# A change to a kernel

A Trainium2 kernel in raw Bass. Each change is traced through the code before it is run; then its result is given, and at the end why.

## The inputs

From the reference program:

~~~python
kernel_name = 'mk_seq_preln_d1_jaxref_r8_3473b1'
~~~

The reference program's inputs, by name, type and shape:

~~~text
L0_attn_tokens: float32 [16, 256, 128]
L0_attn_Wqg: float32 [128, 1280]
L0_attn_Wkv: float32 [128, 1280]
L0_attn_Wout: float32 [1024, 128]
L0_ffn_gate_kernel: float32 [128, 16]
L0_ffn_gate_bias: float32 [16]
L0_ffn_w_gate: float32 [16, 128, 64]
L0_ffn_w_up: float32 [16, 128, 64]
L0_ffn_w_down: float32 [16, 64, 128]
L0_ffn_sw_gate: float32 [128, 128]
L0_ffn_sw_up: float32 [128, 128]
L0_ffn_sw_down: float32 [128, 128]
~~~

## The kernel

This version passes the check below. Parts that the changes do not touch are left out, as marked.

~~~python
from contextlib import ExitStack
import concourse.bass as bass
from concourse import mybir
F32 = mybir.dt.float32
F32R = mybir.dt.float32r
I32 = mybir.dt.int32
ALU = mybir.AluOpType
ACT = mybir.ActivationFunctionType
AX = mybir.AxisListType
P = 128
EPS_LN = 1e-5
INV_EPS = 1e12
MIN_NORM2 = 1e-24
RSQRT_MAGIC = 1597463007.0
SCALE = 2.5
SENTINEL = -2.0e38
def kernel_body(nc, tokens, Wqg, Wkv, Wout, gate_kernel, gate_bias,
                               w_gate, w_up, w_down, sw_gate, sw_up, sw_down, out):
    B, N, D = tokens.shape
    E, _, M = w_gate.shape
    T = N // P
    DV = 64
    H = Wout.shape[0] // DV
    DK = Wqg.shape[1] // H - DV
    NP = H // 2
    EC = E // 2
    FC = EC + 1
    NG = 4
    EG = E // NG
    TOP_K = 4
    HK = H * DK
    HV = H * DV
    SLOTS = NP
    assert D == P and T == 2 and DK == 16 and 2 * M == P and 2 * DV == P and H == E == 16 and FC == 9
    SKIP = ("-", "skip", 0)
    FILL = [
# ... lines 37 to 39 left out
        [("P", "g", 2), ("F", "gu", 5), ("F", "cT", 0), ("F", "gu", 6), ("O", "rT", 0)],
        [("O", "rB", 0), ("O", "rB", 1), ("F", "gu", 7), ("O", "rB", 2), ("L", "xT", 0), ("O", "rB", 3), ("P", "g", 3),
         ("F", "gu", 8)],
        [("O", "y", 0), ("L", "v", 0), ("O", "y", 1), ("F", "cB", 0)],
        [("L", "v", 1), ("L", "qk", 0), ("F", "cB", 1), ("L", "v", 2), SKIP],
        [("L", "qk", 1), ("F", "cB", 2), ("L", "v", 3), ("F", "cB", 3), ("O", "x2T", 0), SKIP],
    ]
    ORDER = [job for slot in FILL for job in slot]
    assert len(FILL) == SLOTS and len(ORDER) % 4 == 0
    OFFSET = {"L": 2, "P": 1, "N": 1, "A": 0, "O": -1, "F": -2, "D": -3}
    JOBS = {"xT": 1, "qk": 2, "v": 4, "g": 4, "ones": 1, "nT": 1, "rT": 1, "rB": 4, "y": 2,
            "x2T": 1, "lg": 1, "gu": FC, "cT": 1, "cB": 4, "y2": 2}
    def stages(s):
        on = {k for k, d in OFFSET.items() if k != "N" and 0 <= s + d < B}
        return on | {"N"} if on & {"P", "O"} else on
    FIRST_STEP, LAST_STEP = -2, B + 2
    with ExitStack() as ctx:
        def sb(name, shape, dt=F32):
            return ctx.enter_context(nc.sbuf_tensor(name, shape, dt))
        def sem(name):
            return ctx.enter_context(nc.semaphore(name))
        wqk = [sb(f"wqk_{k}", [P, 2 * HK], F32R) for k in ("hi", "lo")]
        wv = [sb(f"wv_{k}", [P, HV], F32R) for k in ("hi", "lo")]
        wg = [sb(f"wg_{k}", [P, HV], F32R) for k in ("hi", "lo")]
# ... lines 64 to 69 left out
        ident = sb("ident", [P, P])
        ones32 = sb("ones32", [P, 2, 32])
        pick = sb("pick", [P, 3 * H])
        head16 = sb("head16", [P, 32])
        sel = sb("sel", [P, NP, P], F32R)
        lower = sb("lower", [P, NG, NG])
        RAW = 2 * (HK + HV) + 2 * FC * P
        big = sb("big", [P, max(RAW, 3 * NP * N)])
# ... lines 78 to 88 left out
        qk_rows = [nc.dram_tensor(f"qk_rows{q}", [2 * 2 * NP * 2 * DK, N], F32, kind="Internal").ap() for q in range(2)]
# ... lines 90 to 96 left out
        selraw = sq[:, 0:NP * P].rearrange("p (c n) -> p c n", n=P)
# ... lines 98 to 104 left out
        o_sb = sb("o_sb", [P, T, D])
        def norm_tiles(name, n):
            return {k: sb(f"{name}_{k}", [P, n]) for k in ("m", "y", "t")}
        st1, mv1 = sb("st1", [P, T, 6]), sb("mv1", [P, T, 2])
        st2, mv2 = sb("st2", [P, T, 6]), sb("mv2", [P, T, 2])
        minus_half = sb("minus_half", [P, 1])
        var1, rstd1 = sb("var1", [P, T]), sb("rstd1", [P, T])
        var2, rstd2 = sb("var2", [P, T]), sb("rstd2", [P, T])
        NS = T * H
# ... lines 114 to 126 left out
        EB = E + 8
# ... lines 128 to 132 left out
        carrier, carrier2 = sb("carrier", [P, 1]), sb("carrier2", [1, 1])
        ps_s = [ctx.enter_context(nc.psum_tensor(f"ps_s{k}", [P, 512], F32)) for k in range(2)]
        ps_a = [ctx.enter_context(nc.psum_tensor(f"ps_a{k}", [P, 512], F32)) for k in range(2)]
        ps_f = [ctx.enter_context(nc.psum_tensor(f"ps_f{k}", [P, 512], F32)) for k in range(4)]
        bank = {job[1:]: ps_f[n % 4] for n, job in enumerate(ORDER) if job != SKIP}
        x_loaded, x_back = ([sem(f"{name}{q}") for q in range(2)] for name in ("x_loaded", "x_back"))
        w_loaded = [sem(f"w_loaded{k}") for k in range(3)]
        c_loaded = sem("c_loaded")
        out_stored = sem("out_stored")
        consts_pool, consts_dve = sem("consts_pool"), sem("consts_dve")
        w_hi, w_lo = sem("w_hi"), sem("w_lo")
        done = {k: sem(f"{k}_done") for k in JOBS}
        read = {k: sem(f"{k}_read") for k in JOBS}
# ... lines 146 to 148 left out
        ln1_ready, xh_ready, rstd1_ready, rstd2_ready = sem("ln1_ready"), sem("xh_ready"), sem("rstd1_ready"), sem("rstd2_ready")
# ... lines 150 to 159 left out
        def run_flat(step):
            for s in range(FIRST_STEP, LAST_STEP + 1):
                step(s, s % 2, stages(s), s)
        def wait(eng, semaphore, value):
            if not isinstance(value, int) or value > 0:
                eng.wait_ge(semaphore, value)
        def broadcast(ap, shape, at):
            return ap.unsqueeze(at).broadcast_to(shape)
        QK_LOADS = 12 * 16
        def squares_at(j):
            return sq[:, (j % 2) * 512:(j % 2 + 1) * 512]
        @block.sync
        def _(sp):
            def load_x(b, q):
                sp.dma_start(x_in[q][:], tokens[b].rearrange("(t p) d -> p t d", p=P)).then_inc(x_loaded[q], 16)
            load_x(0, 0)
            sp.dma_start(big[:, 0:HK + HV], Wqg).then_inc(w_loaded[0], 16)
            sp.dma_start(big[:, HK + HV:2 * (HK + HV)], Wkv).then_inc(w_loaded[0], 16)
            load_x(1, 1)
            base = raw_experts
            for w, sw in ((w_gate, sw_gate), (w_up, sw_up)):
                k = 1 if w is w_gate else 2
                sp.dma_start(big[:, base:base + E * M].rearrange("p (e m) -> p e m", m=M),
                             w.rearrange("e h m -> h e m")).then_inc(w_loaded[k], 16)
                sp.dma_start(big[:, base + E * M:base + FC * P], sw).then_inc(w_loaded[k], 16)
                base += FC * P
            sp.dma_start(wout[:], Wout.rearrange("(c p) n -> p c n", p=P)).then_inc(c_loaded, 16)
            sp.dma_start(wdown[:, 0:EC, :], w_down.rearrange("(c e) m h -> (e m) c h", e=2)).then_inc(c_loaded, 16)
            sp.dma_start(wdown[:, EC, :], sw_down).then_inc(c_loaded, 16)
            sp.dma_start(wroute[:], gate_kernel).then_inc(c_loaded, 16)
            sp.dma_start(bias[:], gate_bias.rearrange("(a e) -> a e", a=1).broadcast_to([P, E])).then_inc(c_loaded, 16)
            def store_qk(b, q):
                wait(sp, qk_loaded[q], (b - q) * (QK_LOADS // 2))
                rows = qk_rows[q].rearrange("(l p) n -> p l n", p=P)
                sp.dma_start(rows, qk_parts[:].rearrange("p l a c n -> p (l a c) n").bitcast(F32))\
                  .then_inc(qk_stored[q], 16)
            def load_qk(q):
                rows = qk_rows[q].rearrange("(l a k e d) n -> l a e d k n", l=2, a=2, e=2, d=DK)
                both = qk_rows[q].rearrange("(l m e d) n -> l e d m n", l=2, e=2, d=DK)
                for e in range(2):
                    for slot in range(4):
                        at = 64 * e + DK * slot
                        dst = qkt[q][at:at + DK, :, :, :].bitcast(F32)
                        lq, lk = slot // 2, slot % 2
                        if lq == lk:
                            sp.dma_start(dst.rearrange("p a k n -> p (a k) n"), both[lq, e]).then_inc(qk_loaded[q], 16)
                        else:
                            sp.dma_start(dst[:, 0], rows[lq, 0, e]).then_inc(qk_loaded[q], 16)
                            sp.dma_start(dst[:, 1], rows[lk, 1, e]).then_inc(qk_loaded[q], 16)
            def step(s, q, on, at):
                if "A" in on:
                    wait(sp, read["y"], 2 * (s - 1))
                    sp.dma_start(x_res[q][:], tokens[s].rearrange("(t p) d -> p t d", p=P)).then_inc(x_back[q], 16)
                if "L" in on:
                    b = s + 2
                    if b + 2 < B:
                        sp.wait_ge(ln1_ready, b + 1)
                        load_x(b + 2, q)
                    sp.wait_ge(read["qk"], 2 * b + 2)
                    store_qk(b, q)
                    sp.wait_ge(qk_stored[q], (b - q) * 8 + 16)
                    wait(sp, scores_done, 16 * (b - 1))
                    load_qk(q)
                if "D" in on:
                    sp.wait_ge(read["y2"], (s - 2) * 2)
                    sp.dma_start(out[s - 3].rearrange("(t p) d -> p t d", p=P), o_sb[:])\
                      .then_inc(out_stored, 16)
            for s in range(FIRST_STEP, LAST_STEP + 1):
                step(s, s % 2, stages(s), s)
            sp.wait_ge(out_stored, 16 * B)
        @block.gpsimd
        def _(pool):
            n = [0]
            def built(ins):
                n[0] += 1
                ins.then_inc(consts_pool, 1)
                pool.wait_ge(consts_pool, n[0])
            built(pool.memset(minus_half[:], -0.5))
            built(pool.memset(ident[:], 0.0))
            built(pool.affine_select(out=ident[:], in_=ident[:], compare_op=ALU.not_equal, fill=1.0, base=0,
                                     pattern=[[-1, P]], channel_multiplier=1))
            built(pool.memset(selraw, 0.0))
            for part in range(2):
                view = selraw.rearrange("k c (e m) -> k c e m", e=2)
                built(pool.affine_select(out=view, in_=view, compare_op=ALU.not_equal, fill=1.0, base=-H * part,
                                         pattern=[[-2, NP], [-1, 2], [0, DV]], channel_multiplier=1))
            built(pool.memset(pick[:], 0.0))
            view = pick[:, 0:H].rearrange("p (a j e) -> p a j e", j=4, e=2)
            built(pool.affine_select(out=view, in_=view, compare_op=ALU.not_equal, fill=1.0, base=0,
                                     pattern=[[-2, 2], [-32, 4], [-1, 2]], channel_multiplier=1))
            view = pick[:, H:3 * H].rearrange("p (c j) -> p c j", j=8)
            built(pool.affine_select(out=view, in_=view, compare_op=ALU.not_equal, fill=1.0, base=-8,
                                     pattern=[[-32, 4], [-1, 8]], channel_multiplier=1))
            built(pool.memset(head16[:], 1.0))
            built(pool.affine_select(out=head16[:], in_=head16[:], compare_op=ALU.is_ge, fill=0.0, base=8 * DK,
                                     pattern=[[-DK, 32]], channel_multiplier=1))
            built(pool.affine_select(out=head16[:], in_=head16[:], compare_op=ALU.is_ge, fill=0.0, base=DK - 1 - 8 * DK,
                                     pattern=[[DK, 32]], channel_multiplier=-1))
            def root(dst, src, ready):
                pool.tensor_tensor(dst[:], src[:], minus_half[:].broadcast_to([P, T]), ALU.pow).then_inc(ready, 1)
            def step(s, q, on, at):
                for k in range(SLOTS):
                    if "A" in on:
                        for h in (2 * k, 2 * k + 1):
                            wait(pool, values_done, 8 * s + (h - 4) // 2 + 1)
                            pool.wait_ge(relu_done, 16 * s + h + 1)
                            pool.tensor_tensor(p[h % 4][:], r[h % 2][:], r[h % 2][:], ALU.mult).then_inc(probs_done, 1)
                    if k == 1 and "L" in on:
                        pool.wait_ge(ch_l, 3 * (s + 3))
                        root(rstd1, var1, rstd1_ready)
                    if k == 6 and "O" in on:
                        pool.wait_ge(ch_n, 3 * s)
                        root(rstd2, var2, rstd2_ready)
                    if "P" in on:
                        b = s + 1
                        if k in (4, 5, 6, 7):
                            t, half = divmod(k - 4, 2)
                            pool.wait_ge(vs_ready, b + 1)
                            pool.wait_ge(read["v"], 4 * b + k - 3)
                            view = v[b % 3][:, t, half * 512:(half + 1) * 512].rearrange("p (h d) -> p h d", d=DV)
                            scale = vs[:, t, half * NP:(half + 1) * NP]
                            pool.tensor_tensor(view, view, broadcast(scale, [P, NP, DV], 2), ALU.mult)\
                                .then_inc(v_normed, 1)
            run_flat(step)
        @block.tensor
        def _(pe):
            pe.wait_ge(consts_pool, 12)
            pe.wait_ge(consts_dve, 2)
            weights = {"qk": 2, "v": 3, "g": 4, "gu": 6, "lg": 7, "y": 7, "y2": 7}
            def three(dst, stat, mov):
                pe.matmul(dst, stat[0], mov[0], start=True, stop=False)
                pe.matmul(dst, stat[0], mov[1], start=False, stop=False)
                return pe.matmul(dst, stat[1], mov[0], start=False, stop=True)
            def filler(stage, kind, j, s, q, on, at):
# ... lines 294 to 297 left out
                if at < 3 and kind in weights:
                    pe.wait_ge(w_lo, weights[kind])
                tok = [slice(t * P, (t + 1) * P) for t in range(T)]
                if kind == "xT":
                    pe.wait_ge(ln1_ready, b + 1)
                    for t in range(T):
                        last = pe.transpose(ps[:, tok[t]], xn[:, t, :], ident[:])
                elif kind == "qk":
                    for c in range(2):
                        cols = slice(j * HK + c * P, j * HK + (c + 1) * P)
                        last = three(ps[:, c * N:(c + 1) * N], (wqk[0][:, cols], wqk[1][:, cols]), (xh[xb][:], xl[xb][:]))
                elif kind == "v":
                    if j == 0:
                        pe.wait_ge(xh_ready, b + 1)
                        pe.wait_ge(read["xT"], b + 1)
                    half = slice((j % 2) * 512, (j % 2 + 1) * 512)
                    last = three(ps[:, :], (xh[xb][:, tok[j // 2]], xl[xb][:, tok[j // 2]]), (wv[0][:, half], wv[1][:, half]))
                elif kind == "g":
# ... lines 316 to 360 left out
                elif kind == "gu":
                    if j == 0:
                        pe.wait_ge(read["x2T"], b + 1)
                    cols = slice(j * P, (j + 1) * P)
                    three(ps[:, 0:N], (weg[0][:, cols], weg[1][:, cols]), (x2h[:], x2l[:]))
                    last = three(ps[:, N:2 * N], (weu[0][:, cols], weu[1][:, cols]), (x2h[:], x2l[:]))
                else:
                    pe.wait_ge(read["cB"], 4 * b + 4)
                    for c in range(FC):
                        last = pe.matmul(ps[:, 0:D], it[:, c, tok[j]], wdown[:, c, :],
                                         start=(c == 0), stop=(c == FC - 1))
                last.then_inc(done[kind], 1)
            def wait_for_bank(n, s, at):
                m, d = n - 4, 0
                while True:
                    if m < 0:
                        m, d = m + len(ORDER), d - 1
                    stage, kind, j = ORDER[m]
                    if stage in stages(at + d):
                        break
                    if at + d < FIRST_STEP:
                        return
                    m -= 4
                wait(pe, read[kind], (s + d + OFFSET[stage]) * JOBS[kind] + j + 1)
# ... lines 385 to 395 left out
                        if t == T - 1:
                            last.then_inc(scores_done, 1)
            def step(s, q, on, at):
                n = 0
                for k in range(SLOTS):
                    for stage, kind, j in FILL[k]:
                        if stage in on:
                            wait_for_bank(n, s, at)
                            filler(stage, kind, j, s, q, on, at)
                        n += 1
                    if k < SLOTS - 1:
                        if "A" in on:
                            scores(s, q, k + 1)
                    elif "A" in stages(at + 1):
                        scores(s + 1, 1 - q, 0)
                    if "A" in on:
                        wait(pe, aw_done, 8 * s + k - 1)
                        if k == 0:
                            pe.wait_ge(v_normed, 4 * s + 4)
                        for t in range(T):
                            for e in range(2):
                                h = 2 * k + e
                                if t == 0:
                                    pe.wait_ge(probs_done, 16 * s + h + 1)
                                last = pe.matmul(ps_a[k % 2][64 * e:64 * e + 64, 0:N],
                                                 v[s % 3][:, t, h * DV:(h + 1) * DV], p[h % 4][:, t * N:(t + 1) * N],
                                                 start=(t == 0), stop=(t == T - 1))
                        last.then_inc(values_done, 1)
            run_flat(step)
        @block.scalar
        def _(act):
            act.wait_ge(consts_pool, 3)
            act.activation(carrier2[:], ident[0:1, 0:1], ACT.Silu)
            act.wait_ge(w_loaded[0], 32)
            gq = big[:, 0:HK + HV].rearrange("p (h c) -> p h c", h=H)
            kv = big[:, HK + HV:2 * (HK + HV)].rearrange("p (h c) -> p h c", h=H)
            base = raw_experts
            def heads(w, c):
                return w.rearrange("p (h c) -> p h c", c=c)
            act.activation(heads(wqk[0][:, 0:HK], DK), gq[:, :, 0:DK], ACT.Copy).then_inc(w_hi, 1)
            act.activation(heads(wqk[0][:, HK:2 * HK], DK), kv[:, :, 0:DK], ACT.Copy).then_inc(w_hi, 1)
            act.activation(heads(wv[0][:], DV), kv[:, :, DK:], ACT.Copy).then_inc(w_hi, 1)
            act.activation(heads(wg[0][:], DV), gq[:, :, DK:], ACT.Copy).then_inc(w_hi, 1)
            act.wait_ge(consts_dve, 2)
            def expert_weights():
                act.wait_ge(w_loaded[1], 32)
                act.activation(weg[0][:], big[:, base:base + FC * P], ACT.Copy).then_inc(w_hi, 1)
                act.wait_ge(w_loaded[2], 32)
                act.activation(weu[0][:], big[:, base + FC * P:base + 2 * FC * P], ACT.Copy).then_inc(w_hi, 1)
            def gates(j, s, q):
                b = s + 1
                dst = wt[1 - q][:, 2 * j:2 * j + 2, :]
                act.wait_ge(read["g"], 4 * b + j + 1)
                act.activation(dst, dst, ACT.Tanh).then_inc(gate_ready, 1)
            def evacuate(stage, kind, j, s, q):
                b = s + OFFSET[stage]
                pq = 1 - q
                ps = bank[(kind, j)]
                count = b * JOBS[kind] + j + 1
                if kind == "xT":
                    wait(act, done["g"], 4 * (b - 1))
                    act.wait_ge(done[kind], count)
                    act.activation(xh[q][:], ps[:, 0:N], ACT.Copy).then_inc(xh_ready, 1)
                elif kind == "qk":
                    wait(act, qk_stored[pq], (b - pq) * 8 + 8)
                    act.wait_ge(done[kind], count)
                    whole = ps[:].rearrange("p (c n) -> p c n", n=N)
                    act.activation(qk_parts[:, 0, j, :, :], whole, ACT.Copy)
                    wait(act, done["ones"], b)
                    act.activation(qk_sq[:, j, :, :], whole, ACT.Square).then_inc(qk_squared, 1)
                elif kind == "v":
                    if j == 0:
                        wait(act, values_done, 8 * (b - 2))
                    act.wait_ge(done[kind], count)
                    act.activation(v[b % 3][:, j // 2, (j % 2) * 512:(j % 2 + 1) * 512], ps[:], ACT.Copy)
                    wait(act, sums_done, 4 * b + j - 1)
                    act.activation(squares_at(j), ps[:], ACT.Square).then_inc(read[kind], 1)
                elif kind == "g":
                    if j == 0:
                        wait(act, aw_done, 8 * (b - 1))
                    act.wait_ge(done[kind], count)
                    dst = wt[pq][:, 2 * j:2 * j + 2, :]
                    act.activation(dst, ps[:].rearrange("p (c n) -> p c n", n=N), ACT.Silu).then_inc(read[kind], 1)
                elif kind == "ones":
                    act.wait_ge(done[kind], count)
                    act.activation(n2row[:], ps[:, 0:N], ACT.Copy).then_inc(read[kind], 1)
                elif kind in ("rT", "cT"):
                    spread, uses = (rt, "rB") if kind == "rT" else (ct, "cB")
                    wait(act, done[uses], 4 * b)
                    act.wait_ge(done[kind], count)
                    act.activation(spread[0:2 * H, :], ps[0:2 * H, 0:N], ACT.Copy).then_inc(read[kind], 1)
                elif kind == "x2T":
                    wait(act, done["gu"], FC * b)
                    act.wait_ge(done[kind], count)
                    act.activation(x2t, ps[:, 0:N], ACT.Copy)
                    act.activation(x2h[:], ps[:, 0:N], ACT.Copy).then_inc(x2h_ready, 1)
                elif kind == "lg":
                    act.wait_ge(done[kind], count)
                    act.activation(th[:], ps[:, 0:T * E], ACT.Tanh, scale=0.5).then_inc(read[kind], 1)
                elif kind == "gu":
                    if j == 0:
                        wait(act, done["y2"], 2 * b)
                    act.wait_ge(done[kind], count)
                    act.activation(it[:, j, :], ps[:, 0:N], ACT.Silu).then_inc(silu_done, 1)
            def step(s, q, on, at):
                for k in range(SLOTS):
                    if "A" in on:
                        for h in (2 * k, 2 * k + 1):
                            wait(act, probs_done, 16 * s + h - 1)
                            act.wait_ge(scores_done, 16 * s + h + 1)
                            act.activation(r[h % 2][:], ps_s[h % 2][:], ACT.Relu).then_inc(relu_done, 1)
                    if ("A" in on and k > 0) or ("O" in on and k == 0):
                        pair, b = (k - 1, s) if k > 0 else (NP - 1, s - 1)
                        if pair == 0:
                            wait(act, done["ones"], s + 2)
                            if at == 0:
                                act.wait_ge(w_lo, 4)
                        act.wait_ge(values_done, 8 * b + pair + 1)
                        act.activation(a2[:, pair, :], ps_a[pair % 2][:, 0:N], ACT.Square).then_inc(a2_done, 1)
                    for stage, kind, j in FILL[k]:
                        if stage in on:
                            evacuate(stage, kind, j, s, q)
                        if (kind, j) == ("gu", 4) and "O" in on:
                            act.wait_ge(n_ready, s)
                            act.activation(nn[:], nn[:], ACT.Tanh).then_inc(tanh_n, 1)
                    for stage, kind, j in FILL[k - 1] if k > 0 else ():
                        if kind == "g" and stage in on and at != -1:
                            gates(j, s, q)
                    if at == 0 and k == 5:
                        expert_weights()
                if at == -1:
                    for j in range(4):
                        gates(j, s, q)
            run_flat(step)
        @block.vector
        def _(dve):
            class Chain:
                def __init__(self, semaphore, per, b):
                    self.semaphore, self.per, self.b, self.n = semaphore, per, b, 0
                def __call__(self, ins, apart=False):
                    self.n += 1
                    assert self.n <= self.per
                    ins.then_inc(self.semaphore, 1)
                    dve.wait_ge(self.semaphore, self.b * self.per + self.n)
                    if apart:
                        dve.memset(carrier[:], 0.0)
                def end(self):
                    assert self.n == self.per, self.n
            def seed(link, tiles):
                m, y = tiles["m"][:], tiles["y"][:]
                link(dve.tensor_single_scalar(y.bitcast(I32), m.bitcast(I32), 1, ALU.logical_shift_right))
                link(dve.tensor_scalar(y.bitcast(I32), y.bitcast(I32), -1.0, RSQRT_MAGIC, ALU.mult, ALU.add))
            def newton(link, tiles):
                m, y, t = tiles["m"][:], tiles["y"][:], tiles["t"][:]
                link(dve.tensor_tensor(t, m, y, ALU.mult))
                link(dve.scalar_tensor_tensor(out=t, in0=t, scalar=-0.5, in1=y, op0=ALU.mult, op1=ALU.mult))
                link(dve.scalar_tensor_tensor(out=y, in0=t, scalar=1.5, in1=y, op0=ALU.add, op1=ALU.mult))
            NORM_OPS, P_OPS, O_OPS, F_OPS = 11, 2, 4, 17
            def row_stats(link, x, st, mv, var):
                for t in range(T):
                    last = dve.bn_stats(st[:, t, :], x[:, t, :])
                link(last, apart=True)
                for t in range(T):
                    last = dve.bn_aggr(mv[:, t, :], st[:, t, :])
                link(last)
                link(dve.tensor_scalar(var[:], mv[:, :, 1], EPS_LN, None, ALU.add))
            def normed_rows(x, mv, rstd, dst, ready):
                for t in range(T):
                    last = dve.tensor_scalar(dst[:, t, :], x[:, t, :], mv[:, t, 0:1],
                                             rstd[:, t:t + 1], ALU.subtract, ALU.mult)
                last.then_inc(ready, 1)
            n = [0]
            def built(ins):
                n[0] += 1
                ins.then_inc(consts_dve, 1)
                dve.wait_ge(consts_dve, n[0])
            dve.wait_ge(consts_pool, 12)
            dve.tensor_copy(sel[:], selraw)
            dve.memset(rt[:].bitcast(F32), 0.0)
            dve.memset(ct[:].bitcast(F32), 0.0)
            dve.memset(ones32[:], 0.0)
# ... lines 577 to 588 left out
            def rest(k, w, raw, c):
                dve.wait_ge(w_hi, k)
                lo, hi = w[1], w[0]
                if c:
                    lo, hi = lo.rearrange("p (h c) -> p h c", c=c), hi.rearrange("p (h c) -> p h c", c=c)
                dve.tensor_tensor(lo, raw, hi.bitcast(F32), ALU.subtract).then_inc(w_lo, 1)
            def projection_weights():
                rest(1, [w[:, 0:HK] for w in wqk], gq[:, :, 0:DK], DK)
                rest(2, [w[:, HK:2 * HK] for w in wqk], kv[:, :, 0:DK], DK)
                rest(3, [w[:] for w in wv], kv[:, :, DK:], DV)
                rest(4, [w[:] for w in wg], gq[:, :, DK:], DV)
            def expert_weights():
                rest(5, [w[:] for w in weg], big[:, base:base + FC * P], 0)
                rest(6, [w[:] for w in weu], big[:, base + FC * P:base + 2 * FC * P], 0)
                dve.wait_ge(c_loaded, 80)
                dve.tensor_scalar(bias[:], bias[:], 0.5, None, ALU.add).then_inc(w_lo, 1)
            def low_parts(j, b):
                dve.wait_ge(qk_squared, 2 * b + j + 1)
                dve.tensor_tensor(qk_parts[:, 1, j, :, :], bank[("qk", j)][:].rearrange("p (c n) -> p c n", n=N),
                                  qk_parts[:, 0, j, :, :].bitcast(F32), ALU.subtract).then_inc(read["qk"], 1)
            def sums(j, b):
                t, half = divmod(j, 2)
                dve.wait_ge(read["v"], 4 * b + j + 1)
                dve.tensor_reduce(ssv[:, t, half * NP:(half + 1) * NP],
                                  squares_at(j).rearrange("p (h d) -> p h d", d=DV), AX.X, ALU.add)\
                   .then_inc(sums_done, 1)
            def head_sums(P_on, O_on, s):
                dve.wait_ge(done["nT"], s + 2)
                sums = bank[("nT", 0)][:, 0:T * 3 * H].rearrange("p (t h) -> p t h", t=T)
                if O_on:
                    last = dve.tensor_copy(n2.rearrange("p (t h) -> p t h", t=T), sums[:, :, 0:H])
                if P_on:
                    last = dve.tensor_scalar(ssqk[:], sums[:, :, H:3 * H], MIN_NORM2, None, ALU.max)
                last.then_inc(read["nT"], 1)
            def norms_start(link, P_on, O_on, s):
                if P_on:
                    dve.wait_ge(sums_done, 4 * s + 8)
                dve.wait_ge(read["nT"], s + 2)
                seed(link, nt)
            def head_norms(link, b, c):
                c = c[:].rearrange("p t h -> p (t h)")
                link(dve.tensor_tensor(nn[:], n2, rn2, ALU.mult))
                dve.tensor_tensor(nn[:], nn[:], c, ALU.mult).then_inc(n_ready, 1)
                link(dve.scalar_tensor_tensor(out=bound[:], in0=c, scalar=INV_EPS, in1=rn2, op0=ALU.mult, op1=ALU.min))
                dve.wait_ge(n_ready, b + 1)
            def value_scales(link, b, c):
                link(dve.tensor_scalar(rnv, rnv, INV_EPS, None, ALU.min))
                dve.reciprocal(c[:], ssqk[:, :, 0:H])
                link(dve.reciprocal(rk2[:], ssqk[:, :, H:2 * H]))
                wait(dve, v_normed, 4 * b)
                dve.tensor_tensor(vs[:], rnv, rk2[:], ALU.mult).then_inc(vs_ready, 1)
            def head_scales(link, b):
                dve.wait_ge(tanh_n, b + 1)
                link(dve.tensor_tensor(nn[:], nn[:], bound[:], ALU.mult))
                split(link, rs, nn[:].rearrange("p (t h) -> p t h", t=T), r_ready)
            def split(link, dst, src, ready):
                link(dve.tensor_copy(split_hi[:], src))
                dve.tensor_copy(dst[:, :, 0, :], split_hi[:].bitcast(F32))
                dve.tensor_tensor(dst[:, :, 1, :], src, split_hi[:].bitcast(F32), ALU.subtract).then_inc(ready, 1)
            def route_scores(link, b):
                dve.wait_ge(read["lg"], b + 1)
                link(dve.scalar_tensor_tensor(out=sc[:].rearrange("p (t e) -> p t e", t=T),
                                              in0=th[:].rearrange("p (t e) -> p t e", t=T), scalar=0.5,
                                              in1=broadcast(bias[:], [P, T, E], 1), op0=ALU.mult, op1=ALU.add))
                s4 = sc[:].rearrange("p (g e) -> p g e", e=EG)
                dve.tensor_tensor(pairs[:, :, 0:3], s4[:, :, 0:3], s4[:, :, 1:4], ALU.add)
                dve.tensor_tensor(pairs[:, :, 3:5], s4[:, :, 0:2], s4[:, :, 2:4], ALU.add)
                link(dve.tensor_tensor(pairs[:, :, 5:6], s4[:, :, 0:1], s4[:, :, 3:4], ALU.add))
                link(dve.tensor_reduce(gsum[:], pairs[:], AX.X, ALU.max))
# ... lines 658 to 688 left out
            def step(s, q, on, at):
                pq = 1 - q
                O, F = "O" in on, "F" in on
# ... lines 692 to 696 left out
                def gate_up(cs):
                    for c in cs:
                        dve.wait_ge(silu_done, FC * fb + c + 1)
                        dve.tensor_tensor(it[:, c, :], bank[("gu", c)][:, N:2 * N], it[:, c, :], ALU.mult)\
                           .then_inc(read["gu"], 1)
                def scale_heads(js):
                    for j in js:
                        dve.wait_ge(done["rB"], 4 * b + j + 1)
                        dve.wait_ge(aw_done, 8 * b + 8)
                        part = aw[pq][:, 2 * j:2 * j + 2, :]
                        dve.tensor_tensor(part, bank[("rB", j)][:].rearrange("p (c n) -> p c n", n=N), part, ALU.mult)\
                           .then_inc(read["rB"], 1)
                def scale_hidden(js):
                    for j in js:
                        dve.wait_ge(read["gu"], FC * fb + 2 * j + 2)
                        dve.wait_ge(done["cB"], 4 * fb + j + 1)
                        part = it[:, 2 * j:2 * j + 2, :]
                        dve.tensor_tensor(part, bank[("cB", j)][:].rearrange("p (c n) -> p c n", n=N), part,
                                          ALU.mult).then_inc(read["cB"], 1)
                def output_rows():
                    db = s - 3
                    wait(dve, out_stored, 16 * db)
                    for t in range(T):
                        dve.wait_ge(done["y2"], 2 * db + t + 1)
                        dve.tensor_tensor(o_sb[:, t, :], bank[("y2", t)][:, 0:D], x1[pq][:, t, :], ALU.add)\
                           .then_inc(read["y2"], 1)
                L_on, P_on = "L" in on, "P" in on
                if L_on:
# ... lines 725 to 731 left out
                def gated_heads(k):
                    if ("A" in on and k > 0) or (O and k == 0):
                        pair, ab, ap = (k - 1, s, q) if k > 0 else (NP - 1, b, pq)
                        dve.wait_ge(a2_done, 8 * ab + pair + 1)
                        dve.wait_ge(gate_ready, 4 * ab + pair // 2 + 1)
                        if pair == 0:
                            wait(dve, done["y"], 2 * (s - 1))
                        dve.tensor_tensor(aw[ap][:, pair, :], ps_a[pair % 2][:, 0:N], wt[ap][:, pair, :], ALU.mult)\
                           .then_inc(aw_done, 1)
                def head_norm_roots():
                    norms_start(link_norms, P_on, O, s)
                    for _ in range(3):
                        newton(link_norms, nt)
                def residual_row(t):
                    dve.wait_ge(done["y"], 2 * b + t + 1)
                    dve.tensor_tensor(x1[pq][:, t, :], bank[("y", t)][:, 0:D], x_res[pq][:, t, :], ALU.add)\
                       .then_inc(read["y"], 1)
                for k in range(SLOTS):
# ... lines 750 to 782 left out
                    if k == 3:
# ... lines 784 to 789 left out
                        if P_on:
                            value_scales(link_p, s + 1, rq2[pq])
                            link_p.end()
                        if at == FIRST_STEP:
                            projection_weights()
                            dve.wait_ge(w_lo, 4)
                        if L_on:
                            wait(dve, done["xT"], s + 2)
                            dve.wait_ge(rstd1_ready, s + 3)
                            normed_rows(x_in[q], mv1, rstd1, xn, ln1_ready)
                        if F:
                            gate_up([6])
                    if k == 4:
                        if O:
# ... lines 804 to 809 left out
                        if L_on:
                            dve.wait_ge(xh_ready, s + 3)
                            dve.tensor_tensor(xl[q][:], bank[("xT", 0)][:, 0:N], xh[q][:].bitcast(F32), ALU.subtract)\
                               .then_inc(read["xT"], 1)
                        if O:
                            scale_heads([3])
                        if F:
                            gate_up([8])
                    if k == 5:
                        gated_heads(k)
                        if at == 0:
                            expert_weights()
                            dve.wait_ge(w_lo, 7)
                        if O:
                            dve.wait_ge(x_back[pq], (b - pq) * 8 + 16)
                            residual_row(0)
                        if L_on:
                            sums(0, s + 2)
                        if O:
                            residual_row(1)
                            dve.wait_ge(read["y"], 2 * b + 2)
# ... lines 831 to 834 left out
                    if k == 6:
                        gated_heads(k)
                        if L_on:
                            sums(1, s + 2)
                            low_parts(0, s + 2)
                        if F:
                            scale_hidden([1])
                        if O:
                            wait(dve, done["lg"], b)
                            dve.wait_ge(rstd2_ready, b + 1)
                            normed_rows(x1[pq], mv2, rstd2, xn2, ln2_ready)
                        if L_on:
                            sums(2, s + 2)
                    if k == 7:
                        gated_heads(k)
                        if L_on:
                            low_parts(1, s + 2)
                        if F:
                            scale_hidden([2])
                        if L_on:
# ... lines 855 to 857 left out
                        if O:
                            dve.wait_ge(x2h_ready, b + 1)
                            dve.tensor_tensor(x2l[:], bank[("x2T", 0)][:, 0:N], x2h[:].bitcast(F32), ALU.subtract)\
                               .then_inc(read["x2T"], 1)
            run_flat(step)
_INS = ["L0_attn_tokens", "L0_attn_Wqg", "L0_attn_Wkv", "L0_attn_Wout", "L0_ffn_gate_kernel", "L0_ffn_gate_bias",
        "L0_ffn_w_gate", "L0_ffn_w_up", "L0_ffn_w_down", "L0_ffn_sw_gate", "L0_ffn_sw_up", "L0_ffn_sw_down"]
def kernel(**inputs):
# ... lines 866 to 870 left out
    for name in _INS:
        a = np.ascontiguousarray(inputs[name])
        arrays[f"in_{name}"] = a
        args.append(nc.dram_tensor(f"in_{name}", a.shape, mybir.dt.from_np(a.dtype), kind="ExternalInput").ap())
    shape = inputs["L0_attn_tokens"].shape
    args.append(nc.dram_tensor("out_0", shape, F32, kind="ExternalOutput").ap())
# ... lines 877 to 880 left out
~~~

## The check

Each version is built for the chip and then run in the instruction-level simulator with its race detector on. The run must end, and the outputs must be finite and agree with the reference within bounds. A version can fail by a data race, a semaphore race, a deadlock, NaN or inf, wrong values, a read of memory that it has not written, or a refusal by the build. The simulator fills memory that was never written with NaN and refuses most reads of bytes that still belong to an earlier tile. The race detector takes semaphore waits and drains, with what follows from them, as order. Queue order serves between TensorE's matmuls and transposes, except in the row-tile case below; on another engine it does not order a compute instruction's write after an earlier compute instruction's read, whatever the distance. It also counts as data races, when nothing orders them, two engines on one PSUM bank and 32-partition quadrant, reads included; two matmuls from different row tiles of one tiling mode into one bank and quadrant; and two Pool instructions in which different Q7 cores both read or both write the same 16 partitions, the cores being counted from each operand's start partition. A wait on an engine's compute instruction covers its earlier compute instructions. Most reads of SBUF or PSUM bytes last written under another tensor's name are refused, padding included.

## Change 1, to the kernel above

~~~diff
--- before.py
+++ after.py
@@ -40,9 +40,9 @@
         [("P", "g", 2), ("F", "gu", 5), ("F", "cT", 0), ("F", "gu", 6), ("O", "rT", 0)],
         [("O", "rB", 0), ("O", "rB", 1), ("F", "gu", 7), ("O", "rB", 2), ("L", "xT", 0), ("O", "rB", 3), ("P", "g", 3),
          ("F", "gu", 8)],
-        [("O", "y", 0), ("L", "v", 0), ("O", "y", 1), ("F", "cB", 0)],
-        [("L", "v", 1), ("L", "qk", 0), ("F", "cB", 1), ("L", "v", 2), SKIP],
-        [("L", "qk", 1), ("F", "cB", 2), ("L", "v", 3), ("F", "cB", 3), ("O", "x2T", 0), SKIP],
+        [("O", "y", 0), ("L", "qk", 0), ("O", "y", 1), ("F", "cB", 0)],
+        [("L", "qk", 1), ("L", "v", 0), ("F", "cB", 1), ("L", "v", 1), SKIP],
+        [("L", "v", 2), ("F", "cB", 2), ("L", "v", 3), ("F", "cB", 3), ("O", "x2T", 0), SKIP],
     ]
     ORDER = [job for slot in FILL for job in slot]
     assert len(FILL) == SLOTS and len(ORDER) % 4 == 0
@@ -136,7 +136,7 @@
         ps_f = [ctx.enter_context(nc.psum_tensor(f"ps_f{k}", [P, 512], F32)) for k in range(4)]
         bank = {job[1:]: ps_f[n % 4] for n, job in enumerate(ORDER) if job != SKIP}
         x_loaded, x_back = ([sem(f"{name}{q}") for q in range(2)] for name in ("x_loaded", "x_back"))
-        w_loaded = [sem(f"w_loaded{k}") for k in range(3)]
+        w_loaded = [sem(f"w_loaded{k}") for k in range(4)]
         c_loaded = sem("c_loaded")
         out_stored = sem("out_stored")
         consts_pool, consts_dve = sem("consts_pool"), sem("consts_dve")
@@ -174,7 +174,7 @@
                 sp.dma_start(x_in[q][:], tokens[b].rearrange("(t p) d -> p t d", p=P)).then_inc(x_loaded[q], 16)
             load_x(0, 0)
             sp.dma_start(big[:, 0:HK + HV], Wqg).then_inc(w_loaded[0], 16)
-            sp.dma_start(big[:, HK + HV:2 * (HK + HV)], Wkv).then_inc(w_loaded[0], 16)
+            sp.dma_start(big[:, HK + HV:2 * (HK + HV)], Wkv).then_inc(w_loaded[3], 16)
             load_x(1, 1)
             base = raw_experts
             for w, sw in ((w_gate, sw_gate), (w_up, sw_up)):
@@ -207,6 +207,10 @@
                             sp.dma_start(dst[:, 0], rows[lq, 0, e]).then_inc(qk_loaded[q], 16)
                             sp.dma_start(dst[:, 1], rows[lk, 1, e]).then_inc(qk_loaded[q], 16)
             def step(s, q, on, at):
+                if "D" in on:
+                    sp.wait_ge(read["y2"], (s - 2) * 2)
+                    sp.dma_start(out[s - 3].rearrange("(t p) d -> p t d", p=P), o_sb[:])\
+                      .then_inc(out_stored, 16)
                 if "A" in on:
                     wait(sp, read["y"], 2 * (s - 1))
                     sp.dma_start(x_res[q][:], tokens[s].rearrange("(t p) d -> p t d", p=P)).then_inc(x_back[q], 16)
@@ -220,10 +224,6 @@
                     sp.wait_ge(qk_stored[q], (b - q) * 8 + 16)
                     wait(sp, scores_done, 16 * (b - 1))
                     load_qk(q)
-                if "D" in on:
-                    sp.wait_ge(read["y2"], (s - 2) * 2)
-                    sp.dma_start(out[s - 3].rearrange("(t p) d -> p t d", p=P), o_sb[:])\
-                      .then_inc(out_stored, 16)
             for s in range(FIRST_STEP, LAST_STEP + 1):
                 step(s, s % 2, stages(s), s)
             sp.wait_ge(out_stored, 16 * B)
@@ -238,23 +238,24 @@
             built(pool.memset(ident[:], 0.0))
             built(pool.affine_select(out=ident[:], in_=ident[:], compare_op=ALU.not_equal, fill=1.0, base=0,
                                      pattern=[[-1, P]], channel_multiplier=1))
-            built(pool.memset(selraw, 0.0))
-            for part in range(2):
-                view = selraw.rearrange("k c (e m) -> k c e m", e=2)
-                built(pool.affine_select(out=view, in_=view, compare_op=ALU.not_equal, fill=1.0, base=-H * part,
-                                         pattern=[[-2, NP], [-1, 2], [0, DV]], channel_multiplier=1))
-            built(pool.memset(pick[:], 0.0))
-            view = pick[:, 0:H].rearrange("p (a j e) -> p a j e", j=4, e=2)
-            built(pool.affine_select(out=view, in_=view, compare_op=ALU.not_equal, fill=1.0, base=0,
-                                     pattern=[[-2, 2], [-32, 4], [-1, 2]], channel_multiplier=1))
-            view = pick[:, H:3 * H].rearrange("p (c j) -> p c j", j=8)
-            built(pool.affine_select(out=view, in_=view, compare_op=ALU.not_equal, fill=1.0, base=-8,
-                                     pattern=[[-32, 4], [-1, 8]], channel_multiplier=1))
-            built(pool.memset(head16[:], 1.0))
-            built(pool.affine_select(out=head16[:], in_=head16[:], compare_op=ALU.is_ge, fill=0.0, base=8 * DK,
-                                     pattern=[[-DK, 32]], channel_multiplier=1))
-            built(pool.affine_select(out=head16[:], in_=head16[:], compare_op=ALU.is_ge, fill=0.0, base=DK - 1 - 8 * DK,
-                                     pattern=[[DK, 32]], channel_multiplier=-1))
+            def tables():
+                built(pool.memset(selraw, 0.0))
+                for part in range(2):
+                    view = selraw.rearrange("k c (e m) -> k c e m", e=2)
+                    built(pool.affine_select(out=view, in_=view, compare_op=ALU.not_equal, fill=1.0, base=-H * part,
+                                             pattern=[[-2, NP], [-1, 2], [0, DV]], channel_multiplier=1))
+                built(pool.memset(pick[:], 0.0))
+                view = pick[:, 0:H].rearrange("p (a j e) -> p a j e", j=4, e=2)
+                built(pool.affine_select(out=view, in_=view, compare_op=ALU.not_equal, fill=1.0, base=0,
+                                         pattern=[[-2, 2], [-32, 4], [-1, 2]], channel_multiplier=1))
+                view = pick[:, H:3 * H].rearrange("p (c j) -> p c j", j=8)
+                built(pool.affine_select(out=view, in_=view, compare_op=ALU.not_equal, fill=1.0, base=-8,
+                                         pattern=[[-32, 4], [-1, 8]], channel_multiplier=1))
+                built(pool.memset(head16[:], 1.0))
+                built(pool.affine_select(out=head16[:], in_=head16[:], compare_op=ALU.is_ge, fill=0.0, base=8 * DK,
+                                         pattern=[[-DK, 32]], channel_multiplier=1))
+                built(pool.affine_select(out=head16[:], in_=head16[:], compare_op=ALU.is_ge, fill=0.0, base=DK - 1 - 8 * DK,
+                                         pattern=[[DK, 32]], channel_multiplier=-1))
             def root(dst, src, ready):
                 pool.tensor_tensor(dst[:], src[:], minus_half[:].broadcast_to([P, T]), ALU.pow).then_inc(ready, 1)
             def step(s, q, on, at):
@@ -267,6 +268,8 @@
                     if k == 1 and "L" in on:
                         pool.wait_ge(ch_l, 3 * (s + 3))
                         root(rstd1, var1, rstd1_ready)
+                    if k == 1 and at == FIRST_STEP:
+                        tables()
                     if k == 6 and "O" in on:
                         pool.wait_ge(ch_n, 3 * s)
                         root(rstd2, var2, rstd2_ready)
@@ -283,8 +286,7 @@
             run_flat(step)
         @block.tensor
         def _(pe):
-            pe.wait_ge(consts_pool, 12)
-            pe.wait_ge(consts_dve, 2)
+            pe.wait_ge(consts_pool, 3)
             weights = {"qk": 2, "v": 3, "g": 4, "gu": 6, "lg": 7, "y": 7, "y2": 7}
             def three(dst, stat, mov):
                 pe.matmul(dst, stat[0], mov[0], start=True, stop=False)
@@ -303,13 +305,13 @@
                     for t in range(T):
                         last = pe.transpose(ps[:, tok[t]], xn[:, t, :], ident[:])
                 elif kind == "qk":
+                    if j == 0:
+                        pe.wait_ge(xh_ready, b + 1)
+                        pe.wait_ge(read["xT"], b + 1)
                     for c in range(2):
                         cols = slice(j * HK + c * P, j * HK + (c + 1) * P)
                         last = three(ps[:, c * N:(c + 1) * N], (wqk[0][:, cols], wqk[1][:, cols]), (xh[xb][:], xl[xb][:]))
                 elif kind == "v":
-                    if j == 0:
-                        pe.wait_ge(xh_ready, b + 1)
-                        pe.wait_ge(read["xT"], b + 1)
                     half = slice((j % 2) * 512, (j % 2 + 1) * 512)
                     last = three(ps[:, :], (xh[xb][:, tok[j // 2]], xl[xb][:, tok[j // 2]]), (wv[0][:, half], wv[1][:, half]))
                 elif kind == "g":
@@ -396,6 +398,9 @@
                         if t == T - 1:
                             last.then_inc(scores_done, 1)
             def step(s, q, on, at):
+                if at == FIRST_STEP + 1:
+                    pe.wait_ge(consts_pool, 12)
+                    pe.wait_ge(consts_dve, 3)
                 n = 0
                 for k in range(SLOTS):
                     for stage, kind, j in FILL[k]:
@@ -424,19 +429,21 @@
             run_flat(step)
         @block.scalar
         def _(act):
-            act.wait_ge(consts_pool, 3)
-            act.activation(carrier2[:], ident[0:1, 0:1], ACT.Silu)
-            act.wait_ge(w_loaded[0], 32)
+            act.wait_ge(consts_pool, 1)
+            act.activation(carrier2[:], minus_half[0:1, 0:1], ACT.Silu)
+            act.wait_ge(w_loaded[0], 16)
             gq = big[:, 0:HK + HV].rearrange("p (h c) -> p h c", h=H)
             kv = big[:, HK + HV:2 * (HK + HV)].rearrange("p (h c) -> p h c", h=H)
             base = raw_experts
             def heads(w, c):
                 return w.rearrange("p (h c) -> p h c", c=c)
             act.activation(heads(wqk[0][:, 0:HK], DK), gq[:, :, 0:DK], ACT.Copy).then_inc(w_hi, 1)
+            act.wait_ge(w_loaded[3], 16)
             act.activation(heads(wqk[0][:, HK:2 * HK], DK), kv[:, :, 0:DK], ACT.Copy).then_inc(w_hi, 1)
-            act.activation(heads(wv[0][:], DV), kv[:, :, DK:], ACT.Copy).then_inc(w_hi, 1)
-            act.activation(heads(wg[0][:], DV), gq[:, :, DK:], ACT.Copy).then_inc(w_hi, 1)
-            act.wait_ge(consts_dve, 2)
+            def value_weights():
+                act.activation(heads(wv[0][:], DV), kv[:, :, DK:], ACT.Copy).then_inc(w_hi, 1)
+                act.activation(heads(wg[0][:], DV), gq[:, :, DK:], ACT.Copy).then_inc(w_hi, 1)
+                act.wait_ge(consts_dve, 3)
             def expert_weights():
                 act.wait_ge(w_loaded[1], 32)
                 act.activation(weg[0][:], big[:, base:base + FC * P], ACT.Copy).then_inc(w_hi, 1)
@@ -515,6 +522,8 @@
                     for stage, kind, j in FILL[k]:
                         if stage in on:
                             evacuate(stage, kind, j, s, q)
+                        if (kind, j) == ("qk", 1) and at == FIRST_STEP:
+                            value_weights()
                         if (kind, j) == ("gu", 4) and "O" in on:
                             act.wait_ge(n_ready, s)
                             act.activation(nn[:], nn[:], ACT.Tanh).then_inc(tanh_n, 1)
@@ -569,8 +578,6 @@
                 n[0] += 1
                 ins.then_inc(consts_dve, 1)
                 dve.wait_ge(consts_dve, n[0])
-            dve.wait_ge(consts_pool, 12)
-            dve.tensor_copy(sel[:], selraw)
             dve.memset(rt[:].bitcast(F32), 0.0)
             dve.memset(ct[:].bitcast(F32), 0.0)
             dve.memset(ones32[:], 0.0)
@@ -592,11 +599,15 @@
                 if c:
                     lo, hi = lo.rearrange("p (h c) -> p h c", c=c), hi.rearrange("p (h c) -> p h c", c=c)
                 dve.tensor_tensor(lo, raw, hi.bitcast(F32), ALU.subtract).then_inc(w_lo, 1)
-            def projection_weights():
+            def query_key_weights():
                 rest(1, [w[:, 0:HK] for w in wqk], gq[:, :, 0:DK], DK)
                 rest(2, [w[:, HK:2 * HK] for w in wqk], kv[:, :, 0:DK], DK)
+            def value_weights():
                 rest(3, [w[:] for w in wv], kv[:, :, DK:], DV)
                 rest(4, [w[:] for w in wg], gq[:, :, DK:], DV)
+                dve.wait_ge(w_lo, 4)
+                dve.wait_ge(consts_pool, 12)
+                built(dve.tensor_copy(sel[:], selraw))
             def expert_weights():
                 rest(5, [w[:] for w in weg], big[:, base:base + FC * P], 0)
                 rest(6, [w[:] for w in weu], big[:, base + FC * P:base + 2 * FC * P], 0)
@@ -790,13 +801,12 @@
                         if P_on:
                             value_scales(link_p, s + 1, rq2[pq])
                             link_p.end()
-                        if at == FIRST_STEP:
-                            projection_weights()
-                            dve.wait_ge(w_lo, 4)
                         if L_on:
                             wait(dve, done["xT"], s + 2)
                             dve.wait_ge(rstd1_ready, s + 3)
                             normed_rows(x_in[q], mv1, rstd1, xn, ln1_ready)
+                        if at == FIRST_STEP:
+                            query_key_weights()
                         if F:
                             gate_up([6])
                     if k == 4:
@@ -824,7 +834,7 @@
                             dve.wait_ge(x_back[pq], (b - pq) * 8 + 16)
                             residual_row(0)
                         if L_on:
-                            sums(0, s + 2)
+                            low_parts(0, s + 2)
                         if O:
                             residual_row(1)
                             dve.wait_ge(read["y"], 2 * b + 2)
@@ -835,8 +845,11 @@
                     if k == 6:
                         gated_heads(k)
                         if L_on:
-                            sums(1, s + 2)
-                            low_parts(0, s + 2)
+                            low_parts(1, s + 2)
+                        if at == FIRST_STEP:
+                            value_weights()
+                        if L_on:
+                            sums(0, s + 2)
                         if F:
                             scale_hidden([1])
                         if O:
@@ -844,11 +857,11 @@
                             dve.wait_ge(rstd2_ready, b + 1)
                             normed_rows(x1[pq], mv2, rstd2, xn2, ln2_ready)
                         if L_on:
-                            sums(2, s + 2)
+                            sums(1, s + 2)
                     if k == 7:
                         gated_heads(k)
                         if L_on:
-                            low_parts(1, s + 2)
+                            sums(2, s + 2)
                         if F:
                             scale_hidden([2])
                         if L_on:
~~~

### Trace

1. Hunks in order.
   - FILL slots 5 to 7: `qk` moves ahead of `v`, and positions and SKIPs stay.
   - `w_loaded` grows to 4 semaphores; the Wkv load uses `w_loaded[3]`.
   - SP: the "D" store of `o_sb` moves from the end of a step to its start.
   - Pool: `selraw`, `pick` and `head16` move into `tables()`, called at k == 1 of step -2.
   - PE: the initial waits become `consts_pool` 3, with 12 and `consts_dve` 3 at step -1; the `xh_ready`/`read["xT"]` waits move from `v` to `qk`.
   - ACT: the Silu warm-up reads `minus_half`; the `wv`/`wg` hi copies move into `value_weights()` after `qk` 1 of step -2.
   - DVE: the `consts_pool` 12 wait and `sel` copy move into `value_weights()` at k == 6; the `wqk` rests stay at k == 3, after `normed_rows`; `low_parts` and `sums` trade places.

2. Banks. Slots 5, 6 and 7 hold 4, 5 and 6 jobs. `len(ORDER) % 4 == 0`, so slot 5 starts at bank 1. The new map is y0:1, qk0:2, y1:3, cB0:0; qk1:1, v0:2, cB1:3, v1:0, SKIP:1; v2:2, cB2:3, v3:0, cB3:1, x2T:2, SKIP:3. The dictionary `bank` and `wait_for_bank` both derive from ORDER, so they follow.

3. Can v0 overwrite bank 2 while qk0 is being read? PE waits on `read["qk"]` at 2b+1. `low_parts(0)` posts that after `qk_squared`, which ACT posts on its second read of the bank. Both readers precede v0. Similarly qk1 in bank 1 waits `read["y"]` from `residual_row(0)`, or `read["xT"]` when O is off. cB3 steps back over SKIP to qk1. When F is off, the search goes back by fours to the last live job. No collision follows.

4. Does DVE k == 5 lock up with PE? DVE runs `residual_row(0)`, `low_parts(0)`, `residual_row(1)`. PE runs y0, qk0, y1. qk0's predecessor in bank 2 is rB3, read at DVE k == 4 by `scale_heads([3])`. ACT evacuates qk0 in its slot 5 with only slot-4 scores and values before it. y1 follows qk0 without needing `low_parts`. The order is consistent.

5. Slots 6 and 7. PE issues qk1, v0, cB1, v1; DVE does `low_parts(1)`, `sums(0)`, `scale_hidden([1])`, later `sums(1)`. v0 needs `low_parts(0)`, already issued in k == 5. cB1 needs y1 read, also k == 5. v1 needs bank 0 free of cB0; cB0's `scale_hidden([0])` falls in left-out lines, and the job formerly in that position (v2) had the same need. v2 waits ACT's read of v0; v3 waits v1; cB2 waits `scale_hidden([1])`. ACT's v3 square needs `sums_done` 4b+2, given by `sums(1)` at k == 6. No cycle.

6. First trip, s = -2, stages {L}. Pool at k == 1 waits `ch_l` 3, runs `root`, then `tables()`. The counts are minus_half 1, ident 2 and 3, selraw 4 to 6, pick 7 to 9, head16 10 to 12, so 12 still marks the end. Each `built` waits for itself, which meets the Trainium skill's GPSIMD warning that successive Pool instructions are no barrier between the cores.

7. ACT posts `w_hi` 1 after `w_loaded[0]` 16 and `w_hi` 2 after `w_loaded[3]` 16. Each semaphore now counts one DMA, so its 16 is that DMA's whole increment. DVE k == 3 issues `normed_rows`, then rests 1 and 2, giving `w_lo` 2. PE qk0 waits `xh_ready` 1, `read["xT"]` 1 and `w_lo` 2. v0 comes later on PE, behind those waits, so its lost waits are covered.

8. Does the delayed value-weight split deadlock? ACT evacuates qk1, posts `w_hi` 3 and 4, then waits `consts_dve` 3. DVE k == 6 runs `low_parts(1)` (needs `qk_squared` 2, already issued by ACT), rests 3 and 4, waits `w_lo` 4 and `consts_pool` 12, then builds `sel`. None of these needs v0. PE v0 waits `w_lo` 3, which comes from rest 3. The chain ends. The former PE and ACT thresholds of `consts_dve` 2 make the `sel` copy the third increment; the two earlier `built` calls lie in left-out lines.

9. `selraw` is `sq[:, 0:1024]` and `squares_at` covers the same columns. For b = 0, v0 and v1 have thresholds -1 and 0, so `sums_done` does not guard them. The question is whether ACT squares over `selraw` before DVE copies it. `act.wait_ge(consts_dve, 3)` stands at the end of `value_weights()`, before v0's evacuation in the same slot. That covers both the Pool writes and the DVE read.

10. Constants read too early? Step -2 has only xT, qk and v on PE; xT needs `ident`, covered by `consts_pool` 3. `scores` is not run for step -1, because "A" is off there. `pick`, `head16` and `sel` are first usable at step -1, behind 12 and 3. The warm-up reads `minus_half[0:1, 0:1]` after count 1, which is its memset. Whether left-out DVE constant lines read a Pool table cannot be seen.

11. Later overlays of `big`. ACT's raw reads of `wv` and `wg` now happen in step -2 slot 6. `a2`'s first write at s = 0 waits `w_lo` 4, and rests 3 and 4 waited on ACT's reads. `g` on PE also waits `w_lo` 4, so `wt` writes follow. v[0] is written after the `consts_dve` 3 wait, itself after `w_lo` 4. The overlay definitions are left out; a printed write ahead of that point is `qk_parts`/`qk_sq`, and nothing printed places those in `big`.

12. `qk_parts` and `qk_sq` reuse. At s = -1 (b = 1, pq = 0), ACT waits `qk_stored[0]` 16, the store of b = 0, which SP issued after `read["qk"]` 2. At s = 0, it waits `qk_stored[1]` 16. `qk_sq` waits `done["ones"]` b; from s = 0 on, ACT already needs that same count at k == 1 for pair 0, so slot 5 can meet it.

13. At s = 0, k == 5, DVE `expert_weights` precedes `low_parts(0)` and needs `w_hi` 5 and 6. ACT evacuates qk0 first, then posts both. qk0 needs nothing from that DVE block.

14. SP with D first. At s = 3 it waits `read["y2"]` 2, from DVE step 3. That chain's printed SP needs are from earlier steps: `x_back[pq]` was loaded in step s-1, sample s's scores were loaded in s-2, and ACT's `qk_stored` belongs to s-1. `x_res[q]` is needed only in step s+1. At LAST_STEP B+2 only D remains, and the final wait is 16·B. The `out_stored` guard on `o_sb` is unchanged, so SP cannot close a loop.

15. DVE loses its `w_lo` 4 wait at k == 3. Rests 1 and 2 write only the low weights, which PE reads behind `w_lo`; the later `w_lo` 4 wait covers their raw reads before any reuse. `ssv` is written later than before, and `norms_start` still waits `sums_done` 4s+8.

16. The forecast is a pass. The riskiest new access is ACT's first square over `sq` while `selraw` is still live, closed by `act.wait_ge(consts_dve, 3)` in `value_weights()`. The remaining risk sits in left-out constant and overlay lines.

Verdict before the run: it passes the check (chance of passing: 88 in 100).

### Result

The version passed the check. It also gave the right result on a Trainium2 chip.

## Why change 1 passed

A near version failed with a data race:

~~~text
RaceCondition: Single-core race (core 0)
READ(xh0) without proper synchronization with prior op WRITE(xh0) which is Activation instruction #4, but this READ is only synchronized with Activation instructions through #3.
Prior Instruction I-6916 : ACT Activation wait:S[xT_done]>=1 out=[dt.float32r@xh0_set:[[256, 128], [1, 256]]] in=[dt.float32@ps_f1_set:[[512, 128], [1, 256]], 0, 1, 0] func=ActivationFunctionType.Copy  update:S[xh_ready]++1
[cut]
~~~

From that version to this one:

~~~diff
--- before.py
+++ after.py
@@ -306,4 +306,7 @@
                         last = pe.transpose(ps[:, tok[t]], xn[:, t, :], ident[:])
                 elif kind == "qk":
+                    if j == 0:
+                        pe.wait_ge(xh_ready, b + 1)
+                        pe.wait_ge(read["xT"], b + 1)
                     for c in range(2):
                         cols = slice(j * HK + c * P, j * HK + (c + 1) * P)
~~~

Moving `qk` ahead of `v` makes `qk` 0 the first matmul to read `xh` and `xl`. The order could most easily break there, because those waits stood under `v`. The change moves `pe.wait_ge(xh_ready, b + 1)` and `pe.wait_ge(read["xT"], b + 1)` into `kind == "qk"`, and `v` follows on the same queue.

The near version lacks exactly these two lines under `qk`. Its message names the ACT copy from `ps_f1` to `xh0`, which increments `xh_ready`, as Activation #4, and says the reader is synchronized only through #3. The printed ACT code gives the Silu and two `wqk` copies as #1 to #3. The reader is likely a `qk` 0 matmul (the reading instruction is cut): its `w_lo` 2 wait covers the DVE rests, which waited on `w_hi` 2, hence #3 and not the `xh` copy.

The rule comes from the check and its message: a read on one engine needs a semaphore wait that reaches the write on another. The skill page agrees that engines run in parallel and meet only through semaphores. In the kernel before the change, `v` 0 carried both waits and stood ahead of `qk` 0 on the PE queue.

The trace in hindsight. Step 7 decided it: `qk` 0 waits `xh_ready` 1, `read["xT"]` 1 and `w_lo` 2, and `v` 0 follows behind. Step 16 ranked the `selraw` overlay as riskiest; the near run shows the moved waits carry the order, and no run shows the case without the `consts_dve` 3 wait. Recounted: bank map, twelve Pool constants, `sums_done` thresholds -1 and 0, `qk_stored` 16. Steps 8, 10 and 11 leaned on left-out constant and overlay lines; step 5 leaned on the left-out place of `scale_hidden([0])`. The pass settles these doubts for the simulator, and the chip gave the right result too.

To carry over. When jobs are reordered on an engine's queue, find the new first reader of each buffer written by another engine, and check that the waits formerly carried by the old first reader now stand before it.
